# Three-layer mean-aggregation graph network with normalised residual and edge-weight matrix product

A Trainium2 kernel in raw Bass, and a series of changes to it. Each change is traced through the code, then its result is given.

The 3125 nodes are held as 25 tiles of 125 rows, and each of three layers multiplies the tiles by `wn` for messages and by `ws` for the node's own term. The Vector engine builds one-hot tiles from which the Tensor engine sums `counts`, and `aggregate` multiplies `counts` by the high and low halves of `messages` into the `agg` banks; `make_h` scales by `inv_deg` and adds the own term. Between layers the Tensor engine transposes each tile into `turn[0]`, the Scalar engine keeps it, and it travels through `feat_t` in DRAM. In the last layer the Vector engine adds `x` and normalises, the Tensor engine multiplies by `w1` into `mix`, and `finish` adds, normalises and hands `res_sb` to the Pool queue for storing. Counting semaphores order all of this, `Steps` makes the Vector engine wait for its own results, and a final check sets `general`, which selects a slower general path.

## The inputs

The reference program's inputs, by name, type and shape:

~~~text
x: float32 [3125, 256]
src: int32 [53125]
dst: int32 [53125]
edge_weight: float32 [53125]
L0_gnn_W_self: float32 [3, 256, 256]
L0_gnn_W_neigh: float32 [3, 256, 256]
L0_gnn_bias: float32 [3, 256]
~~~

## The kernel

This version passes the check below. Parts that the changes do not touch are left out, as marked.

~~~python
from contextlib import ExitStack
import concourse.bass as bass
from concourse import mybir
ALU = mybir.AluOpType
ACT = mybir.ActivationFunctionType
AX = mybir.AxisListType
F32 = mybir.dt.float32
F16 = mybir.dt.float16
BF16 = mybir.dt.bfloat16
I32 = mybir.dt.int32
N = 3125
D = 256
E = 53125
LAYERS = 3
NP = 125
NT = N // NP
G5 = 5
NG = N // G5
GT = NG // NT
WIN = 128
ROWS = E // NP
KT = D // 128
LO = 2048.0
CHUNKS = (7, 6, 6, 6)
CW = max(CHUNKS)
STARTS = [sum(CHUNKS[:c]) for c in range(len(CHUNKS))]
BANKS = (4, 3, 3, 3, 3, 3, 3, 3)
BANK_STARTS = [sum(BANKS[:u]) for u in range(len(BANKS))]
NB_TILE = len(BANKS)
NB_ROW = G5 * NB_TILE
NC_ROW = G5 * len(CHUNKS)
BUILD_SUMS = 22
EARLY_BANKS = 4
GW = 56
GH = GW // 2
GS = 7
NL = 9
LW = 15 * NL
EPS = 1e-5
MAGIC = 12582912.0
HI_MAX = 60000.0
SLOTS = 3
def before(v, period, slots):
    if v >= slots:
        return v - slots
    last = (period - 1) - ((period - 1 - v) % slots)
    return last - period
def after(engine, sem, count):
    if isinstance(count, int) and count <= 0:
        return
    engine.wait_ge(sem, count)
class Steps:
    def __init__(self, engine, sem):
        self.engine, self.sem, self.base, self.start, self.k = engine, sem, 0, 0, 0
    def row(self, j, per):
        self.start, self.k = self.base + per * j, 0
    def end_rows(self, per):
        assert self.k == per, (self.k, per)
        self.base += G5 * per
        self.start, self.k = self.base, 0
    def __call__(self, instruction):
        instruction.then_inc(self.sem, 1)
        self.k += 1
        self.engine.wait_ge(self.sem, self.start + self.k)
    def done(self):
        self.base += self.k
        self.start, self.k = self.base, 0
def build(nc, x, pairs, dst, heads, ew, w_self, w_neigh, bias, bias_cols, out, feat_t, g_feat, g_matrix):
    with ExitStack() as ctx:
        def sb(name, shape, dt):
            return ctx.enter_context(nc.sbuf_tensor(name, shape, dt))
        def ps(name, shape):
            return ctx.enter_context(nc.psum_tensor(name, shape, F32))
        def sem(name):
            return ctx.enter_context(nc.semaphore(name))
# ... lines 76 to 111 left out
        def area(base, k, n, view=tmp):
            return view[:, base:base + k * n].rearrange("p (k n) -> p k n", k=k)
# ... lines 114 to 131 left out
        win_v, win_q = work[0:GW, 712:712 + WIN], work[0:GW, 840:840 + WIN]
        factor = work[:, 712:712 + D].bitcast(BF16).rearrange("p (q f) -> p q f", q=2)
        turned = work[:, 968:968 + 3 * GW].rearrange("p (q g) -> p q g", q=3)
        hot_j = work[:, 1136:1136 + 5 * GW // 2].bitcast(BF16).rearrange("p (g j) -> p g j", j=5)
        parts = hot_mem[:, 2552:2552 + 15 * GW].bitcast(BF16).rearrange("p (q g j) -> p q g j", q=3, j=5)
        part = work[:, 1696:1696 + GW // 2].bitcast(BF16)
        ut_sb = work[:, 0:2 * D].rearrange("p (q k n) -> p q k n", q=2, k=KT)[:, :, :, 0:NP]
        res_sb = work[0:NP, 512:512 + 2 * D].rearrange("p (q f) -> p q f", q=2)
        agg = [ps(f"agg{q}", [128, 512]) for q in range(3)]
        own = [ps(f"own{q}", [128, 512]) for q in range(2)]
        turn = [ps(f"turn{q}", [128, 512]) for q in range(2)]
        mix = ps("mix", [128, 512])
        built = [turn[1], mix]
        msg = [own[1], agg[0], own[0], agg[1]]
        rows_in, heads_in = sem("rows_in"), sem("heads_in")
        found_in, win_in, win_w_in = sem("found_in"), sem("win_in"), sem("win_w_in")
        bias_in, bias_row_in, wn_in, ws_in = sem("bias_in"), sem("bias_row_in"), sem("wn_in"), sem("ws_in")
        feat_loaded = [sem(f"feat_loaded{q}") for q in range(G5)]
        x_turned_stored = [sem(f"x_turned_stored{q}") for q in range(G5)]
        feat_stored = [sem(f"feat_stored{q}") for q in range(SLOTS)]
# ... lines 152 to 171 left out
        x_tiles = x.rearrange("(r p b) f -> r p b f", r=G5, p=NP)
        out_tiles = out.rearrange("(r p b) f -> r p b f", r=G5, p=NP)
        self_w = w_self.rearrange("l (k p) n -> l p k n", p=128)
        neigh_w = w_neigh.rearrange("l (k p) n -> l p k n", p=128)
        def wide_slot(q):
            return feat_in[:, q, :] if q < SLOTS else feat_out[:, (2, 0)[q - SLOTS], :]
        def h_of(layer, b):
            return rest[:, 1, :] if layer == 2 and b % G5 == 4 else h_sb[:, b % G5 % 2, :]
        def halves(slot):
            return slot[:, 0:KT * NP].rearrange("p (k n) -> p k n", k=KT)
        def out_slot(q):
            return feat_out[:, q, 0:KT * NP].rearrange("p (k n) -> p k n", k=KT)
        per_row = [len([b for b in range(G5) if b % SLOTS == q]) for q in range(SLOTS)]
        def nth(n, j, b):
            if b < 0:
                j, b = j - 1, b + G5
            return per_row[b % SLOTS] * (G5 * n + j) + b // SLOTS + 1
        def loaded(n, j, b):
            if n % 2:
                return per_row[b % SLOTS] * (G5 * (n // 2) + j) + b // SLOTS + 1 + G5 * ((n + 1) // 2)
            return (per_row[b] * G5 * (n // 2) if b < SLOTS else 0) + G5 * ((n + 1) // 2) + j + 1
        def rows(engine, body):
            body(0)
            with engine.Fori(1, G5) as j:
                body(j)
        def gen(base, n, view=tmp):
            return view[:, base:base + n]
# ... lines 199 to 224 left out
        def _(sp):
            sp.dma_start(heads_i, heads.rearrange("(a r) -> a r", a=1).broadcast_to([NP, ROWS])
                         ).then_inc(heads_in, 16)
            sp.dma_start(bias_t[:, :, :], bias_cols).then_inc(bias_in, 16)
            sp.dma_start(wn[:, :, :], neigh_w[0]).then_inc(wn_in, 16)
            sp.dma_start(ws[:, :, :], self_w[0]).then_inc(ws_in, 16)
            def load_x(j, b):
                after(sp, feat_read, G5 * j + b - G5 + 1)
                sp.dma_start(wide_slot(b)[0:NP, :], x_tiles[j, :, b, :]).then_inc(feat_loaded[b], 16)
            def store_x(j):
                for b in range(G5):
                    sp.wait_ge(xt_kept, G5 * j + b + 1)
                    sp.dma_start(feat_t[0, G5 * j + b], x_turned[:, b, :]).then_inc(x_turned_stored[b], 16)
                    if j + 1 < G5:
                        load_x(j + 1, b)
            for b in range(G5):
                load_x(0, b)
            for j in range(G5):
                store_x(j)
            def load_features(layer, n):
                def load(j):
                    if n == 1:
                        for q in range(G5 if j == 0 else 0):
                            sp.wait_ge(x_turned_stored[q], 16 * G5)
                    elif n % 2 == 0:
                        for q in range(SLOTS):
                            sp.wait_ge(feat_stored[q], 16 * per_row[q] * (G5 * (layer - 1) + j + 1))
                    for b in range(G5):
                        q, slot = b % SLOTS, feat_in[:, b % SLOTS, :]
                        if n % 2 == 0:
                            q, slot = b, wide_slot(b)
                            if j > 0:
                                sp.wait_ge(feat_read, NT * n + G5 * (j - 1) + b + 1)
                            elif b < SLOTS:
                                sp.wait_ge(feat_read, NT * n + before(b, G5, SLOTS) + 1)
                            else:
                                out_q = (2, 0)[b - SLOTS]
                                sp.wait_ge(feat_stored[out_q], 16 * per_row[out_q] * G5 * layer)
                        elif j == 0 and b < SLOTS:
                            sp.wait_ge(feat_read, NT * n - G5 + b + 1)
                        else:
                            sp.wait_ge(feat_read, NT * n + G5 * j + before(b, G5, SLOTS) + 1)
                        sp.dma_start(slot[:, 0:KT * NP], feat_t[layer, G5 * j + b]).then_inc(feat_loaded[q], 16)
                        if n == 5:
                            if j == 0 and b < SLOTS:
                                sp.wait_ge(feat_read, NT * n)
                                sp.wait_ge(feat_stored[b], 16 * per_row[b] * G5 * (LAYERS - 1))
                            after(sp, h_ok, 2 * NT + G5 * j + before(b, G5, SLOTS) + 1)
                            sp.dma_start(feat_out[0:NP, b % SLOTS, :], x_tiles[j, :, b, :]
                                         ).then_inc(x_loaded[b % SLOTS], 16)
                for j in range(G5):
                    load(j)
            for layer in range(LAYERS):
                if layer:
                    load_features(layer, 2 * layer)
                    sp.wait_ge(feat_read, 2 * NT * layer)
                    sp.dma_start(ws[:, :, :], self_w[layer]).then_inc(ws_in, 16)
                load_features(layer, 2 * layer + 1)
                if layer + 1 < LAYERS:
                    sp.wait_ge(feat_read if layer else msg_ok, NT * (2 * layer + 1))
                    sp.dma_start(wn[:, :, :], neigh_w[layer + 1]).then_inc(wn_in, 16)
        @block.gpsimd
        def _(pool):
            nc.gpsimd.memset(ident[:, :], 0.0).then_inc(pool_step, 1)
            nc.gpsimd.iota(thr_i, pattern=[[NG, 5]], base=0, channel_multiplier=G5).then_inc(constants, 1)
            nc.gpsimd.iota(ramp, pattern=[[1, NP], [0, CW]], base=0, channel_multiplier=0,
# ... lines 291 to 295 left out
            nc.gpsimd.memset(square[:, :], 0.0).then_inc(range_seen, 1)
            pool.wait_ge(rows_at, 1)
            for t in range(5):
                nc.gpsimd.indirect_dma_start(
# ... lines 300 to 312 left out
            def see_tile(layer, j, b):
# ... lines 314 to 316 left out
                tile = messages[:, G5 * j + b, 0:D]
                nc.gpsimd.tensor_tensor(square[:, :], tile, tile, ALU.mult).then_inc(range_seen, 1)
                pool.wait_ge(range_seen, at + 3)
                nc.gpsimd.tensor_tensor(squares[:, :], squares[:, :], square[:, :], ALU.add).then_inc(range_seen, 1)
            def see_range(layer):
                def row(j):
                    for b in range(G5):
                        see_tile(layer, j, b)
                rows(pool, row)
            nc.gpsimd.memset(lo_scale, LO).then_inc(pool_step, 1)
            pool.wait_ge(pool_step, 2)
            def low(j):
# ... lines 329 to 337 left out
            nc.gpsimd.iota(ramp_d, pattern=[[1, D]], base=0, channel_multiplier=0,
                           allow_small_or_imprecise_dtypes=True).then_inc(late_ok, 1)
            pool.dma_start(bias_row, bias[LAYERS - 1:LAYERS, :].broadcast_to([NP, D])).then_inc(bias_row_in, 16)
            see_range(1)
            pool.wait_ge(bias_row_in, 16)
            def store_out(j, b):
                j, b = (j - 1, b + G5) if b < 0 else (j, b)
                pool.wait_ge(res_ok, G5 * j + b + 1)
                pool.dma_start(out_tiles[j, :, b, :], res_sb[:, b % 2, :]).then_inc(out_stored[b % 2], 16)
# ... lines 347 to 361 left out
            def general_path():
                nc.gpsimd.iota(g_ramp, pattern=[[1, N]], base=0, channel_multiplier=0,
                               allow_small_or_imprecise_dtypes=True).then_inc(g_const, 1)
                nc.gpsimd.iota(g_part, pattern=[[0, 1]], base=0, channel_multiplier=1).then_inc(g_const, 1)
                nc.gpsimd.memset(g_zero, 0.0).then_inc(g_zeroed, 1)
                pool.wait_ge(g_zeroed, 1)
                nc.gpsimd.memset(g_rows[:, D:D + 1], 1.0).then_inc(g_const, 1)
                nc.gpsimd.memset(g_c[:, 31:32], 0.0).then_inc(g_carried, 1)
                with pool.Fori(0, ROWS) as r:
                    pool.wait_ge(g_w_in, r * 16 + 16)
                    pool.wait_ge(g_idx_ok, r + 1)
                    pool.wait_ge(g_carried, r + 1)
                    nc.gpsimd.tensor_tensor(g_c[:, 31:32], g_zero[:, 0:1], g_zero[:, 0:1], ALU.add
                                            ).then_inc(g_carried, 1)
                    nc.gpsimd.indirect_dma_start(
                        out=g_matrix, out_offset=bass.IndirectOffsetOnAxis(ap=g_idx[:, 0:1], axis=0),
                        in_=g_w, in_offset=None, bounds_check=D * D - 1, oob_is_err=False).then_inc(g_scat, 16)
                for layer in range(LAYERS):
                    with pool.Fori(0, ROWS) as r:
                        pool.wait_ge(g_got, r + (layer * ROWS + 1))
                        pool.wait_ge(g_carried, r + ((layer + 1) * ROWS + 1))
                        nc.gpsimd.tensor_tensor(g_c[:, 31:32], g_zero[:, 0:1], g_zero[:, 0:1], ALU.add
                                                ).then_inc(g_carried, 1)
                        nc.gpsimd.indirect_dma_start(
                            out=g_rows[:, 0:D], out_offset=None, in_=x if layer == 0 else g_feat[layer - 1],
                            in_offset=bass.IndirectOffsetOnAxis(ap=g_idx[:, 0:1], axis=0),
                            bounds_check=N - 1, oob_is_err=False).then_inc(g_hot_rows, 16)
            if_general(pool, general_path)
        @block.tensor
        def _(pe):
            pe.wait_ge(constants, 3)
            pe.wait_ge(wn_in, 16)
            def first_messages(j):
                def message(j, b):
# ... lines 396 to 424 left out
            ins.then_inc(keys_turned, 1)
            pe.wait_ge(keys_kept, 4)
            def count(j, b, g):
                k = max(k for k in range(NB_TILE) if BANK_STARTS[k] <= g)
                u, at = b * NB_TILE + k, (g - BANK_STARTS[k]) * NP
                if g in STARTS:
                    pe.wait_ge(hot_ok, NC_ROW * j + b * len(CHUNKS) + STARTS.index(g) + 1)
                if at == 0:
                    after(pe, kept, NB_ROW * j + before(u, NB_ROW, 2) + 1)
# ... lines 434 to 443 left out
            def turn_h(layer, j, b):
                t = NT * layer + G5 * j + b
                pe.wait_ge(h_ok, t + 1)
                after(pe, ht_kept, t)
                for k in range(KT):
                    ins = nc.tensor.transpose(turn[0][:, k * NP:(k + 1) * NP],
                                              h_of(layer, b)[:, k * 128:(k + 1) * 128], ident[0:NP, 0:NP])
                ins.then_inc(h_turned, 1)
            def aggregate(layer):
                n = 2 * layer + 1
                def mix_h(j, b):
                    t = G5 * j + b
                    pe.wait_ge(ht_kept, 2 * NT + t + 1)
                    after(pe, out_ok, t)
                    for k in range(KT):
                        ins = nc.tensor.matmul(mix[0:NP, 0:D], ut_sb[:, b % G5 % 2, k, :], w1[:, k, :],
                                               start=(k == 0), stop=(k == KT - 1))
                    ins.then_inc(mixed, 1)
# ... lines 462 to 476 left out
                def row(j, build=False, edges=False, scattering=False):
                    for b in range(G5):
# ... lines 479 to 485 left out
                        for q in range(NT):
                            if not lagged and q in (0, 4):
                                pe.wait_ge(lo_ok, NT * (layer + 1) - (3 if q == 0 else 0))
                            ins = nc.tensor.matmul(agg[b % 3][0:NP, :], counts[:, G5 * q + b, bass.ds(j * NP, NP)],
                                                   messages[:, q, :], start=(q == 0), stop=(q == NT - 1))
                            if q == NT - 1:
                                ins.then_inc(agg_ok, 1)
                            if q == 6:
                                pe.wait_ge(feat_loaded[b % SLOTS], 16 * loaded(n, j, b))
                                after(pe, read, base + G5 * j + before(b, G5, 2) + 1)
                                for k in range(KT):
# ... lines 497 to 509 left out
                            while build and g < GT and g * BUILD_SUMS < (q + 1) * GT:
                                count(j + 1, b, g)
                                g += 1
                pe.wait_ge(ws_in, 16 * (layer + 1))
                if layer == 0:
                    row(0, build=True)
# ... lines 516 to 523 left out
                    row(3, edges=True, scattering=True)
                    row(4, scattering=True)
                else:
                    rows(pe, row)
                if layer == 2:
                    mix_h(G5, -2)
                    turn_h(2, G5, -1)
                    mix_h(G5, -1)
                    pe.wait_ge(checks_ok, 1)
                    nc.tensor.matmul(turn[1][0:1, 0:2], small[:, 45:46], small[:, 43:45], start=True, stop=True
                                     ).then_inc(checked, 1)
            def messages_of(layer):
                n = 2 * layer
                pe.wait_ge(wn_in, 16 * (layer + 1))
                def row(j):
                    first = isinstance(j, int) and j == 0
                    for b in range(G5):
                        if first and b == 0:
                            pe.wait_ge(h_ok, NT * layer - 1)
                        if first and b == 2:
                            turn_h(layer - 1, G5, -1)
                        pe.wait_ge(feat_loaded[b], 16 * loaded(n, j, b))
                        after(pe, rest_ok, NT * layer + G5 * j + before(b, G5, 4) + 1)
                        for k in range(KT):
                            ins = nc.tensor.matmul(msg[b % 4][0:NP, 0:D], halves(wide_slot(b))[:, k, :],
                                                   wn[:, k, :], start=(k == 0), stop=(k == KT - 1))
                        ins.then_inc(feat_read, 1)
                rows(pe, row)
# ... lines 552 to 557 left out
            def general_path():
                pe.wait_ge(g_const, 3)
                with pe.Fori(0, ROWS) as r:
                    pe.wait_ge(g_key_ok, r + 1)
                    nc.tensor.transpose(turn[0][0:NP, 0:NP], g_keys, ident[0:NP, 0:NP]).then_inc(g_keys_t, 1)
                pe.wait_ge(g_in, 32)
                banks = agg + own + turn + [mix]
                for layer in range(LAYERS):
                    with pe.Fori(0, ROWS) as r:
                        pe.wait_ge(g_hot_rows, r * 16 + 16 * (layer * ROWS + 1))
                        pe.wait_ge(g_hot_ok, r + (layer * ROWS + 1))
                        for t in range(NT):
                            if t >= len(banks):
                                pe.wait_ge(g_added, r * NT + (layer * ROWS * NT + t - len(banks) + 1))
                            nc.tensor.matmul(banks[t % len(banks)][0:NP, 0:D + 1], g_hot[:, t * NP:(t + 1) * NP],
                                             g_rows, start=True, stop=True).then_inc(g_summed, 1)
                    pe.wait_ge(g_in, 32 + 32 * (layer + 1))
                    with pe.Fori(0, NT) as t:
                        at = t + (NT * layer + 1)
                        pe.wait_ge(g_tile_in, at * 32)
                        pe.wait_ge(g_mean_ok, at)
                        for q, side in enumerate((g_h, g_mean)):
                            for k in range(KT):
                                ins = nc.tensor.transpose(agg[0][:, (2 * q + k) * NP:(2 * q + k + 1) * NP],
                                                          side[:, k * 128:(k + 1) * 128], ident[0:NP, 0:NP])
                        ins.then_inc(g_turned, 1)
                        pe.wait_ge(g_kept, at if layer < 2 else t * 2 + (2 * NT + 1))
                        for q in range(4):
                            ins = nc.tensor.matmul(own[0][0:NP, 0:D], g_t[:, q, :], (ws, wn)[q // 2][:, q % 2, :],
                                                   start=(q == 0), stop=(q == 3))
                        ins.then_inc(g_prod, 1)
                        if layer == 2:
                            pe.wait_ge(g_unit, t + 1)
                            for k in range(KT):
                                ins = nc.tensor.transpose(agg[0][:, k * NP:(k + 1) * NP],
                                                          g_mean[:, k * 128:(k + 1) * 128], ident[0:NP, 0:NP])
                            ins.then_inc(g_turned, 1)
                            pe.wait_ge(g_kept, t * 2 + (2 * NT + 2))
                            for k in range(KT):
                                ins = nc.tensor.matmul(own[1][0:NP, 0:D], g_t[:, k, :], w1[:, k, :],
                                                       start=(k == 0), stop=(k == 1))
                            ins.then_inc(g_prod, 1)
            if_general(pe, general_path)
        @block.scalar
        def _(act):
            act.dma_start(rows_a, dst[0:E].rearrange("(p n) -> p n", n=ROWS)).then_inc(rows_in, 16)
            act.dma_start(rows_b, dst[1:E + 1].rearrange("(p n) -> p n", n=ROWS)).then_inc(rows_in, 16)
            def hi_of(layer, j, b):
                nc.scalar.activation(messages[:, G5 * j + b, 0:D], msg[b % 4][0:NP, 0:D], ACT.Copy).then_inc(hi_ok, 1)
            def first_row(j):
                def hi(j, b):
# ... lines 609 to 611 left out
                for b in range(G5):
                    tile = G5 * j + b
                    act.wait_ge(feat_read, tile + 1)
                    after(act, x_turned_stored[b], 16 * j)
                    after(act, msg_ok, tile - G5 + 1)
# ... lines 617 to 626 left out
            for bank, keys in ((own, key_src), (turn, key_dst)):
                nc.scalar.activation(keys[:, 0:4 * NP].rearrange("p (t g) -> p t g", t=4),
                                     bank[0][:, :].rearrange("p (t g) -> p t g", g=WIN)[:, :, 0:NP],
                                     ACT.Copy).then_inc(keys_kept, 1)
                nc.scalar.activation(keys[:, 4 * NP:NG], bank[1][:, 0:NP], ACT.Copy).then_inc(keys_kept, 1)
            act.wait_ge(bias_in, 16)
            act.wait_ge(win_w_in, 16)
            act.wait_ge(lo_ok, NT)
# ... lines 635 to 645 left out
            def keep_h(layer, j, b):
                j, b = (j - 1, b + G5) if b < 0 else (j, b)
                q, t = b % SLOTS, NT * layer + G5 * j + b
                act.wait_ge(h_turned, t + 1)
                after(act, feat_stored[q], 16 * (nth(layer, j, b) - 1))
                for k in range(KT):
                    ins = nc.scalar.activation(out_slot(q)[:, k, :], turn[0][:, k * NP:(k + 1) * NP], ACT.Relu,
                                               bias=bias_t[:, layer, k:k + 1])
                ins.then_inc(ht_kept, 1)
                act.wait_ge(ht_kept, t + 1)
                act.dma_start(feat_t[layer + 1, G5 * j + b], feat_out[:, q, 0:KT * NP]
                              ).then_inc(feat_stored[q], 16)
            def keep_both(j):
                for b in range(G5):
# ... lines 660 to 670 left out
            def keep_hi(layer):
                act.wait_ge(agg_ok, NT * layer)
                act.wait_ge(range_seen, 2 * NT * layer + 2)
                def row(j):
                    for b in range(G5):
                        act.wait_ge(feat_read, 2 * NT * layer + G5 * j + b + 1)
                        hi_of(layer, j, b)
                        if isinstance(j, int) and b == 1:
                            keep_h(layer - 1, G5, -1)
                rows(act, row)
            keep_hi(1)
            def keep_row(j):
                for b in range(G5):
                    if not (isinstance(j, int) and j == 0 and b == 0):
                        keep_h(1, j, b - 1)
# ... lines 686 to 698 left out
            def row(j):
                for b in range(G5):
# ... lines 701 to 704 left out
                    nc.scalar.activation(ut_sb[:, b % 2, :, :],
                                         turn[0][:, 0:KT * NP].rearrange("p (k n) -> p k n", k=KT),
                                         ACT.Copy).then_inc(ht_kept, 1)
                    if not (isinstance(j, int) and b == 0):
                        root(root2_ok, 19, var2_ok, t)
            rows(act, row)
            root(root2_ok, 19, var2_ok, NT)
            def general_path():
                act.dma_start(g_bias, bias.rearrange("(a l) d -> a (l d)", a=1).broadcast_to([NP, LAYERS * D])
                              ).then_inc(g_in, 16)
                act.wait_ge(g_zeroed, 1)
                for half in range(2):
                    act.dma_start(g_matrix.rearrange("(p n) a -> p (n a)", n=1024)[:, half * 512:half * 512 + 512],
                                  g_zero[0:64, :]).then_inc(g_cleared, 16)
                act.wait_ge(g_cleared, 32)
                with act.Fori(0, ROWS) as r:
                    act.dma_start(g_pair, pairs[bass.ds(r * NP, NP), :]).then_inc(g_pair_in, 16)
                    act.dma_start(g_w, ew[bass.ds(r * NP, NP)].rearrange("(p a) -> p a", a=1)).then_inc(g_w_in, 16)
                    act.wait_ge(g_scat, r * 16 + 16)
                act.dma_start(w1, g_matrix.rearrange("(k p n) a -> p k (n a)", k=KT, p=128)).then_inc(g_in, 16)
                for layer in range(LAYERS):
                    with act.Fori(0, ROWS) as r:
                        act.dma_start(g_pair, pairs[bass.ds(r * NP, NP), :]).then_inc(g_pair_in, 16)
                        act.wait_ge(g_added, (r + (layer * ROWS + 1)) * NT)
                    act.dma_start(wn[:, :, :], neigh_w[layer]).then_inc(g_in, 16)
                    act.dma_start(ws[:, :, :], self_w[layer]).then_inc(g_in, 16)
                    feat = x if layer == 0 else g_feat[layer - 1]
                    to = out if layer == LAYERS - 1 else g_feat[layer]
                    with act.Fori(0, NT) as t:
                        act.dma_start(g_h, feat[bass.ds(t * NP, NP), :]).then_inc(g_tile_in, 16)
                        act.dma_start(g_x, x[bass.ds(t * NP, NP), :]).then_inc(g_tile_in, 16)
                        for q in range(2 if layer == 2 else 1):
                            act.wait_ge(g_turned, t + (NT * layer + 1) if layer < 2 else t * 2 + (2 * NT + 1 + q))
                            n = 4 if q == 0 else 2
                            nc.scalar.activation(g_t[:, 0:n, :],
                                                 agg[0][:, 0:n * NP].rearrange("p (q n) -> p q n", q=n),
                                                 ACT.Copy).then_inc(g_kept, 1)
                            if layer == 2:
                                act.wait_ge(g_var, t * 2 + (1 + q))
                                nc.scalar.activation(g_c[:, 8:9], g_c[:, 7:8], ACT.Sqrt, bias=small[:, 40:41]
                                                     ).then_inc(g_root, 1)
                        act.wait_ge(g_st_ok, t + (NT * layer + 1))
                        act.dma_start(to[bass.ds(t * NP, NP), :], g_st).then_inc(g_stored, 16)
                        act.wait_ge(g_stored, t * 16 + 16 * (NT * layer + 1))
                act.wait_ge(g_stored, 16 * NT * LAYERS)
            if_general(act, general_path)
        @block.vector
        def _(dve):
# ... lines 753 to 756 left out
            step(v.memset(small[:, 40:41], EPS))
            dve.wait_ge(heads_in, 16)
            step(v.tensor_copy(heads_f, heads_i))
            for t in range(5):
                step(v.tensor_scalar(junk, heads_f, thr[:, t:t + 1], 0.0, ALU.is_lt, ALU.add,
                                     accum_out=cnt[:, t:t + 1]))
            step(v.tensor_scalar(head_row, cnt, 1.0, 0.0, ALU.subtract, ALU.max))
            v.tensor_copy(row_i, head_row).then_inc(rows_at, 1)
            dve.wait_ge(rows_in, 32)
            step(v.tensor_tensor(junk, rows_a, rows_b, ALU.is_gt))
            step(v.tensor_reduce(small[:, 41:42], junk, AX.X, ALU.max))
            def first_rest(j, b):
                tile = G5 * j + b
                dve.wait_ge(hi_ok, tile + 1)
                v.tensor_tensor(rest_all[:, tile, :], msg[b % 4][0:NP, 0:D], messages[:, tile, 0:D],
                                ALU.subtract).then_inc(rest_ok, 1)
            def first_rests(j):
                for b in range(G5):
                    first_rest(j, b)
# ... lines 776 to 781 left out
            step(v.scalar_tensor_tensor(out=head_row, in0=head_row, scalar=float(NP), in1=fine,
                                        op0=ALU.mult, op1=ALU.add))
            v.tensor_copy(start_i, head_row).then_inc(windows_at, 1)
            def split(layer, tile, b):
                dve.wait_ge(hi_ok, NT * layer + tile + 1)
                after(dve, lo_ok, NT * layer + tile - b + before(b, G5, 2) + 1)
                v.tensor_tensor(rest[:, b % 2, :], msg[b % 4][0:NP, 0:D], messages[:, tile, 0:D],
                                ALU.subtract).then_inc(rest_ok, 1)
                dve.wait_ge(rest_ok, NT * layer + tile + 1)
                v.tensor_scalar(messages[:, tile, D:2 * D], rest[:, b % 2, :], LO, None, ALU.mult).then_inc(lo_ok, 1)
            def split_rows(layer):
                dve.wait_ge(agg_ok, NT * layer)
                dve.wait_ge(h_ok, NT * layer)
                def row(j):
                    for b in range(G5):
                        split(layer, G5 * j + b, b)
# ... lines 798 to 821 left out
            step(v.scalar_tensor_tensor(out=vd, in0=vd, scalar=1.0, in1=va, op0=ALU.add, op1=ALU.mult))
            v.tensor_scalar(vd, vd, 1.0, None, ALU.subtract).then_inc(keys_ok, 1)
            step(v.scalar_tensor_tensor(out=slot_j, in0=jd, scalar=1.0, in1=va, op0=ALU.add, op1=ALU.mult))
            step(v.tensor_copy(win_s[:, :], f_src[:, 0, :]))
            step(v.tensor_scalar(win_j[:, :], slot_j[:, 0, :], 1.0, None, ALU.subtract))
            dve.wait_ge(keys_kept, 4)
            def degree_of(t, j):
                step(v.tensor_scalar(no_use, slot_j[:, t, :], float(j + 1), 0.0, ALU.is_equal, ALU.add,
                                     accum_out=degree[:, G5 * t + j:G5 * t + j + 1]))
            def make_hot(j, w, degrees=False):
                b, c = divmod(w, len(CHUNKS))
                n = CHUNKS[c]
                after(dve, summed, NB_ROW * j + 2 * (w - 2) + 2)
                for q, keys in enumerate((key_src, key_dst)):
                    ins = v.tensor_tensor(
                        hot[:, w % 2, q, 0:NP * n].rearrange("p (v n) -> p v n", n=n), ramp[:, :, 0:n],
                        keys[:, bass.ds(j * NP + b * GT + STARTS[c], n)].unsqueeze(1).broadcast_to([128, NP, n]),
                        ALU.is_equal)
                ins.then_inc(hot_ok, 1)
                if degrees:
                    for i in range(c, G5, len(CHUNKS)):
                        degree_of(b, i)
            for w in range(NC_ROW):
                make_hot(0, w, degrees=True)
            step(v.tensor_scalar(inv_deg[:, :], degree[:, :], 1.0, None, ALU.max))
            step(v.reciprocal(inv_deg[:, :], inv_deg[:, :]))
            step(v.scalar_tensor_tensor(out=inv_deg[:, :], in0=degree[:, :], scalar=0.0, in1=inv_deg[:, :],
                                        op0=ALU.is_gt, op1=ALU.mult))
            step.done()
            def make_h(layer, j, b):
                t = NT * layer + G5 * j + b
                dve.wait_ge(agg_ok, t + 1)
                agg_sb = rest[:, 0, :]
                step(v.tensor_scalar(agg_sb, agg[b % 3][0:NP, D:2 * D], 1.0 / LO, None, ALU.mult))
                step(v.tensor_tensor(agg_sb, agg_sb, agg[b % 3][0:NP, 0:D], ALU.add))
                after(dve, h_turned, NT * layer + G5 * j + before(b, G5, 2) + 1)
                return v.scalar_tensor_tensor(out=h_of(layer, b), in0=agg_sb,
                                              scalar=inv_deg[:, bass.ds(G5 * j + b, 1)], in1=own[b % 2][0:NP, 0:D],
                                              op0=ALU.mult, op1=ALU.add)
            def row0(j, last=False):
                step.row(j, 2 * G5)
                for b in range(G5):
                    for w in range(4 * b + 2, 4 * b + 6):
                        if w < NC_ROW:
                            make_hot(j + 1, w)
                        elif not last:
                            make_hot(j + 2, w - NC_ROW)
                    make_h(0, j, b).then_inc(h_ok, 1)
# ... lines 870 to 897 left out
            def make_factor(g):
                after(dve, scattered, g - 1)
                v.tensor_scalar(factor[:, g % 2, :], ramp_d, turned[:, 1, g:g + 1], None,
                                ALU.is_equal).then_inc(factor_ok, 1)
# ... lines 902 to 945 left out
            def norm(value, at, t, var, root):
                step(v.bn_stats(small[:, at:at + 6], value))
                v.memset(small[:, 60:61], 0.0)
                v.bn_aggr(small[:, at + 6:at + 8], small[:, at:at + 6]).then_inc(var, 1)
                dve.wait_ge(root, t + 1)
                step(v.reciprocal(small[:, at + 9:at + 10], small[:, at + 8:at + 9]))
            def nth2(j, b):
                return (3, 2)[b % 2] * j + b // 2 + 1
            def finish(j, b):
                j, b = (j - 1, b + G5) if b < 0 else (j, b)
                t = G5 * j + b
                r = res_sb[:, b % 2, :]
                dve.wait_ge(mixed, t + 1)
                after(dve, out_stored[b % 2], 16 * (nth2(j, b) - 1))
                v.tensor_tensor(r, h_of(2, b), mix[0:NP, 0:D], ALU.add).then_inc(out_ok, 1)
                dve.wait_ge(out_ok, t + 1)
                norm(r, 12, t, var2_ok, root2_ok)
                v.tensor_scalar(r, r, small[:, 18:19], small[:, 21:22], ALU.subtract, ALU.mult).then_inc(res_ok, 1)
            def row2(j):
                step.row(j, 7 * G5)
                if not isinstance(j, int):
                    step.start = step.start - 2
                for b in range(G5):
                    t = G5 * j + b
                    make_h(2, j, b).then_inc(own_read, 1)
                    dve.wait_ge(own_read, t + 1)
                    z = h_of(2, b)
                    dve.wait_ge(xb_ok, t + 1)
                    step(v.tensor_tensor(z, z, feat_out[0:NP, b % SLOTS, :], ALU.add))
                    norm(z, 0, t, var_ok, root_ok)
                    v.tensor_scalar(z, z, small[:, 6:7], small[:, 9:10], ALU.subtract, ALU.mult).then_inc(h_ok, 1)
                    if not (isinstance(j, int) and b == 0):
                        finish(j, b - 1)
# ... lines 979 to 982 left out
            step.start = step.base
            dve.wait_ge(range_seen, 2 * NT * LAYERS + 2)
            step(v.tensor_reduce(small[:, 42:43], squares[:, :], AX.X, ALU.add))
            step(v.tensor_scalar(small[:, 42:43], small[:, 42:43], HI_MAX * HI_MAX, None, ALU.is_lt))
            step(v.scalar_tensor_tensor(out=small[:, 43:44], in0=small[:, 41:42], scalar=1.0,
                                        in1=small[:, 42:43], op0=ALU.add, op1=ALU.subtract))
            step(v.tensor_reduce(small[:, 44:45], degree[:, :], AX.X, ALU.add))
            v.memset(small[:, 45:46], 1.0).then_inc(checks_ok, 1)
            finish(G5, -1)
            dve.wait_ge(checked, 1)
            step(v.tensor_scalar(small[0:1, 46:47], turn[1][0:1, 1:2], float(E), None, ALU.not_equal))
            step(v.tensor_scalar(small[0:1, 47:48], turn[1][0:1, 0:1], 0.0, None, ALU.is_gt))
            step(v.tensor_tensor(small[0:1, 46:47], small[0:1, 46:47], small[0:1, 47:48], ALU.max))
            v.tensor_copy(general[0:1, 0:1], small[0:1, 46:47]).then_inc(general_ok, 1)
            def general_path():
                dve.wait_ge(g_const, 3)
                one = Steps(dve, g_step)
                one(v.tensor_copy(g_c[:, 0:1], g_part))
                one(v.tensor_scalar(g_later, g_ramp[:, 0:NP], g_c[:, 0:1], None, ALU.is_gt))
                one.done()
                per = 7
                with dve.Fori(0, ROWS) as r:
# ... lines 1005 to 1011 left out
                    one(v.scalar_tensor_tensor(out=g_c[:, 5:6], in0=g_c[:, 5:6], scalar=-float(D * D),
                                               in1=g_c[:, 3:4], op0=ALU.add, op1=ALU.mult))
                    v.tensor_scalar(g_keys, g_zero[:, 0:NP], g_c[:, 5:6], None, ALU.add).then_inc(g_key_ok, 1)
                    dve.wait_ge(g_keys_t, r + 1)
                    one(v.scalar_tensor_tensor(out=g_same, in0=turn[0][0:NP, 0:NP], scalar=g_c[:, 5:6], in1=g_later,
# ... lines 1017 to 1020 left out
                    dve.wait_ge(g_step2, r + 1)
                    v.tensor_scalar(g_idx, g_c[:, 10:11], float(D * D), None, ALU.add).then_inc(g_idx_ok, 1)
                assert one.k == per
                one.base += ROWS * per
# ... lines 1025 to 1032 left out
                for layer in range(LAYERS):
                    one(v.memset(g_sum, 0.0))
                    one.done()
                    with dve.Fori(0, ROWS) as r:
# ... lines 1037 to 1039 left out
                        one(v.tensor_copy(g_c[:, 1:2], g_pair[:, 0:1]))
                        v.tensor_scalar(g_hot, g_ramp, g_c[:, 1:2], None, ALU.is_equal).then_inc(g_hot_ok, 1)
                        banks = agg + own + turn + [mix]
                        for t in range(NT):
# ... lines 1044 to 1050 left out
                    with dve.Fori(0, NT) as t:
# ... lines 1052 to 1055 left out
                        one(v.reciprocal(g_c[:, 3:4], g_c[:, 2:3]))
                        v.tensor_scalar(g_mean, g_sum[:, t, 0:D], g_c[:, 3:4], None, ALU.mult).then_inc(g_mean_ok, 1)
                        dve.wait_ge(g_prod, at if layer < 2 else t * 2 + (2 * NT + 1))
                        one(v.tensor_tensor(g_st, own[0][0:NP, 0:D], g_bias[:, layer * D:(layer + 1) * D], ALU.add))
                        if layer < 2:
                            v.tensor_scalar(g_st, g_st, 0.0, None, ALU.max).then_inc(g_st_ok, 1)
                        else:
                            dve.wait_ge(g_tile_in, at * 32)
# ... lines 1064 to 1076 left out
_OUT = (N, D)
def kernel(x, src, dst, edge_weight, L0_gnn_W_self, L0_gnn_W_neigh, L0_gnn_bias):
# ... lines 1079 to 1096 left out
    args = [nc.dram_tensor(k, v.shape, mybir.dt.from_np(v.dtype), kind="ExternalInput").ap()
            for k, v in arrays.items()]
    out = nc.dram_tensor("out", _OUT, F32, kind="ExternalOutput").ap()
    feat_t = nc.dram_tensor("feat_t", (LAYERS, NT, 128, KT * NP), F32, kind="Internal").ap()
    g_feat = [nc.dram_tensor(f"g_feat{q}", (N, D), F32, kind="Internal").ap() for q in range(LAYERS - 1)]
    g_matrix = nc.dram_tensor("g_matrix", (D * D, 1), F32, kind="Internal").ap()
# ... lines 1103 to 1105 left out
~~~

## The check

Each version is built for the chip and then run in the instruction-level simulator with its race detector on. The run must end, and the outputs must be finite and agree with the reference within bounds. A version can fail by a data race (a PSUM bank conflict among them), a semaphore race, a deadlock, NaN or inf, wrong values, a read of memory that it has not written, or a refusal by the build. The simulator fills memory that was never written with NaN and refuses most reads of bytes that still belong to an earlier tile.

## Change 1, to the kernel above

~~~diff
--- before.py
+++ after.py
@@ -994,6 +994,7 @@
             step(v.tensor_scalar(small[0:1, 47:48], turn[1][0:1, 0:1], 0.0, None, ALU.is_gt))
             step(v.tensor_tensor(small[0:1, 46:47], small[0:1, 46:47], small[0:1, 47:48], ALU.max))
             v.tensor_copy(general[0:1, 0:1], small[0:1, 46:47]).then_inc(general_ok, 1)
+            finish(G5, -1)
             def general_path():
                 dve.wait_ge(g_const, 3)
                 one = Steps(dve, g_step)
~~~

The change adds a second `finish(G5, -1)` call on the Vector engine, after `general_ok` is incremented. Two things are to be checked: whether the repeated writes to `res_sb[:, 0, :]` are ordered against the Pool queue's store of the last tile, and whether the extra increments of `out_ok`, `var2_ok` and `res_ok` leave every wait on them and on `root2_ok` correct.

`finish(G5, -1)` resolves to j = 4, b = 4, t = 24, so `r` is `res_sb[:, 0, :]`. `nth2(4, 4)` is 12 + 2 + 1 = 15, and `after(dve, out_stored[b % 2], 16 * (nth2(j, b) - 1))` asks for 224, the count of the fourteen earlier stores from this slot. The first call raises `res_ok` to 25, which lets `store_out` begin the fifteenth store; it reads the slot and brings `out_stored[0]` to 240 when done.

The second call asks for 224 again, which is already met. Between the calls the Vector queue waits only for `checked` and its own steps, and neither follows that store. Its `v.tensor_tensor(r, ...)` can therefore overwrite the slot while the store reads it, and unnormalised sums can reach `out`.

On the other engines the printed waits on `out_ok` end at 24 and those on `res_ok` at 25, so counts of 26 release nothing early there. The second call's own `dve.wait_ge(out_ok, t + 1)` asks for 25, which the first add already supplied, so its `bn_stats` does not wait for the repeated add, a second fault. The second `norm` finds `root2_ok` at 25 and reuses the root of the same values. The write to `res_sb`, which stands ahead of that `out_ok` wait, is the first race.

Verdict: it fails with a data race.

Result: the version failed with a data race.

~~~text
RaceCondition: Single-core race (core 0)
WRITE(hot) without proper synchronization with prior op READ(hot) that updates out_stored0 to 240, but this WRITE only waited on out_stored0 >= 224. The prior op is SDMA packets on SWDGE queue 0 (qPoolDynamic) engines 0,1,2,3,4,5,6,7,8,9,10,11,12,13,14,15 (#36 on engine 0).
Prior Instruction I-1162 :  PL DMACopy wait:S[res_ok]>=25 out=[dt.float32@out_set+641024:[[1280, 125], [1, 256]]] in=[dt.float32@hot_set+512:[[1750, 125], [1, 256]]] queue=qPoolDynamic mode=Copy oob_is_err=True cce_op=AluOpType.bypass single_packet=False ant_dge_precooked=False  update:S[out_stored0]+=16
[cut]
~~~

## Change 2, to the kernel above

~~~diff
--- before.py
+++ after.py
@@ -40,6 +40,7 @@
 MAGIC = 12582912.0
 HI_MAX = 60000.0
 SLOTS = 3
+WINDOWS_AT = 10
 def before(v, period, slots):
     if v >= slots:
         return v - slots
@@ -135,6 +136,7 @@
         hot_j = work[:, 1136:1136 + 5 * GW // 2].bitcast(BF16).rearrange("p (g j) -> p g j", j=5)
         parts = hot_mem[:, 2552:2552 + 15 * GW].bitcast(BF16).rearrange("p (q g j) -> p q g j", q=3, j=5)
         part = work[:, 1696:1696 + GW // 2].bitcast(BF16)
+        rest_of = [rest[:, 0, :], rest[:, 1, :], work[0:NP, 1276:1276 + D]]
         ut_sb = work[:, 0:2 * D].rearrange("p (q k n) -> p q k n", q=2, k=KT)[:, :, :, 0:NP]
         res_sb = work[0:NP, 512:512 + 2 * D].rearrange("p (q f) -> p q f", q=2)
         agg = [ps(f"agg{q}", [128, 512]) for q in range(3)]
@@ -237,10 +239,18 @@
                     sp.dma_start(feat_t[0, G5 * j + b], x_turned[:, b, :]).then_inc(x_turned_stored[b], 16)
                     if j + 1 < G5:
                         load_x(j + 1, b)
-            for b in range(G5):
+            load_x(0, 0)
+            sp.dma_start(wn[:, :, :], neigh_w[0]).then_inc(wn_in, 16)
+            for b in range(1, G5):
                 load_x(0, b)
+            sp.dma_start(bias_t[:, :, :], bias_cols).then_inc(bias_in, 16)
+            sp.dma_start(ws[:, :, :], self_w[0]).then_inc(ws_in, 16)
             for j in range(G5):
                 store_x(j)
+            def store_h(layer, tile):
+                q = tile % G5 % SLOTS
+                sp.wait_ge(ht_kept, NT * layer + tile + 1)
+                sp.dma_start(feat_t[layer + 1, tile], feat_out[:, q, 0:KT * NP]).then_inc(feat_stored[q], 16)
             def load_features(layer, n):
                 def load(j):
                     if n == 1:
@@ -265,6 +275,10 @@
                         else:
                             sp.wait_ge(feat_read, NT * n + G5 * j + before(b, G5, SLOTS) + 1)
                         sp.dma_start(slot[:, 0:KT * NP], feat_t[layer, G5 * j + b]).then_inc(feat_loaded[q], 16)
+                        if n % 2 and layer + 1 < LAYERS and G5 * j + b >= 4:
+                            store_h(layer, G5 * j + b - 4)
+                        if n % 2 == 0 and (j, b) in ((0, 2), (1, 1)):
+                            store_h(layer - 1, NT - 2 + j)
                         if n == 5:
                             if j == 0 and b < SLOTS:
                                 sp.wait_ge(feat_read, NT * n)
@@ -281,6 +295,8 @@
                     sp.dma_start(ws[:, :, :], self_w[layer]).then_inc(ws_in, 16)
                 load_features(layer, 2 * layer + 1)
                 if layer + 1 < LAYERS:
+                    store_h(layer, NT - 4)
+                    store_h(layer, NT - 3)
                     sp.wait_ge(feat_read if layer else msg_ok, NT * (2 * layer + 1))
                     sp.dma_start(wn[:, :, :], neigh_w[layer + 1]).then_inc(wn_in, 16)
         @block.gpsimd
@@ -675,7 +691,7 @@
                     for b in range(G5):
                         act.wait_ge(feat_read, 2 * NT * layer + G5 * j + b + 1)
                         hi_of(layer, j, b)
-                        if isinstance(j, int) and b == 1:
+                        if isinstance(j, int) and b == 2:
                             keep_h(layer - 1, G5, -1)
                 rows(act, row)
             keep_hi(1)
@@ -760,8 +776,8 @@
             for t in range(5):
                 step(v.tensor_scalar(junk, heads_f, thr[:, t:t + 1], 0.0, ALU.is_lt, ALU.add,
                                      accum_out=cnt[:, t:t + 1]))
-            step(v.tensor_scalar(head_row, cnt, 1.0, 0.0, ALU.subtract, ALU.max))
-            v.tensor_copy(row_i, head_row).then_inc(rows_at, 1)
+                step(v.tensor_scalar(head_row[:, t:t + 1], cnt[:, t:t + 1], 1.0, 0.0, ALU.subtract, ALU.max))
+                v.tensor_copy(row_i[:, t:t + 1], head_row[:, t:t + 1]).then_inc(rows_at, 1)
             dve.wait_ge(rows_in, 32)
             step(v.tensor_tensor(junk, rows_a, rows_b, ALU.is_gt))
             step(v.tensor_reduce(small[:, 41:42], junk, AX.X, ALU.max))
~~~

The change adds Sync-queue loads of `wn`, `bias_t` and `ws`, adds `store_h` there, moves the leftover `keep_h`, and fills `row_i` by columns. Two things are to be checked: whether `wn_in` reaching 16 means that no load of `wn` is still in flight, and whether `feat_stored` counts still identify the stores their waiters need, given the store in `keep_h`.

The Sync queue already has a load of `wn` from `neigh_w[0]` among its first four, and the diff adds the same line after `load_x(0, 0)`. That call's `after` count is 0 - 5 + 1 = -4, so it does not wait, and both loads are issued with no wait between them. The Trainium skill's "DMA: Bandwidth & Descriptors" says that two DMAs on one queue are not ordered in their writes without a semaphore wait. `wn_in` at 16 can therefore stand while a load still writes `wn`.

Both loads carry equal values, so the overlap alone would not corrupt a chip's `wn`. The count could: 32 already satisfies `messages_of(1)` before `neigh_w[1]` has landed.

`keep_h` still stores each tile with 16 on `feat_stored[q]`, and `store_h` adds 16 for the same tile. A row of slot 0 yields 64 where waiters expect 32, a second fault. A third is `rows_at`, incremented five times against a wait for 1. `store_h` waits for `ht_kept` and `rows_at` follows `heads_in`, so the unguarded second `wn` load is met first.

Verdict: it fails with a data race.

Result: the version failed with a data race.

~~~text
RaceCondition: Single-core race (core 0)
WRITE(wn) without proper synchronization with prior op WRITE(wn) that updates wn_in to 16, but this WRITE only waited on wn_in >= 0. Both are SDMA packets (numbered per (queue, engine) ring, over the whole run, in the order their producers registered them): prior is packets on HWDGE queue of SP (qSPDynamicHW) engines 0,1,2,3,4,5,6,7,8,9,10,11,12,13,14,15 (#2 on engine 0); current is packets on HWDGE queue of SP (qSPDynamicHW) engines 0,1,2,3,4,5,6,7,8,9,10,11,12,13,14,15 (#5 on engine 0): same ring (engine 0), but no packet from #2 up to (not including) #5 carries DMB or WB, and a bit on the l [cut]
[cut]
~~~

## Change 3, to the kernel above

~~~diff
--- before.py
+++ after.py
@@ -828,6 +828,10 @@
             def degree_of(t, j):
                 step(v.tensor_scalar(no_use, slot_j[:, t, :], float(j + 1), 0.0, ALU.is_equal, ALU.add,
                                      accum_out=degree[:, G5 * t + j:G5 * t + j + 1]))
+            for t in range(2):
+                for j in range(G5):
+                    degree_of(t, j)
+            dve.wait_ge(keys_kept, 4)
             def make_hot(j, w, degrees=False):
                 b, c = divmod(w, len(CHUNKS))
                 n = CHUNKS[c]
@@ -838,9 +842,8 @@
                         keys[:, bass.ds(j * NP + b * GT + STARTS[c], n)].unsqueeze(1).broadcast_to([128, NP, n]),
                         ALU.is_equal)
                 ins.then_inc(hot_ok, 1)
-                if degrees:
-                    for i in range(c, G5, len(CHUNKS)):
-                        degree_of(b, i)
+                if degrees and w > 1 and w - 2 < 3 * G5:
+                    degree_of(2 + (w - 2) // G5, (w - 2) % G5)
             for w in range(NC_ROW):
                 make_hot(0, w, degrees=True)
             step(v.tensor_scalar(inv_deg[:, :], degree[:, :], 1.0, None, ALU.max))
~~~

The change computes the first ten `degree` columns before the first `make_hot` and spreads the other fifteen over calls `w = 2` to `16`, with another `keys_kept` wait. Two things are to be checked: whether all 25 columns of `degree` are written exactly once before `inv_deg` reads them, and whether the early writes to `no_use` touch no bytes that another engine still reads.

The new loops call `degree_of(t, j)` for t = 0, 1 and j = 0 to 4, which writes columns `G5 * t + j` = 0 to 9. In `make_hot` the test `w > 1 and w - 2 < 3 * G5` admits w = 2 to 16 of the 20 calls, and `degree_of(2 + (w - 2) // G5, (w - 2) % G5)` writes columns 10 to 24. All 25 are written once. Each goes through `step`, which waits on the Vector queue for its own increment, so all are complete before `inv_deg` reads `degree`. The total stays at 25 steps, so `step.base` keeps its value for later thresholds.

The first write to `no_use` now directly follows `dve.wait_ge(keys_kept, 4)`. In the kernel above it followed `make_hot(0, 0)`, whose `summed` count is 2 * (0 - 2) + 2 = -2, so `after` returned without waiting. No cross-engine wait lies between the two positions, and every call writes the same bytes, so no other engine's read loses its ordering. Columns of `degree` also move ahead of `summed` waits in `make_hot`, but in the printed code only Vector instructions name `degree`. The repeated `keys_kept` wait is already met, and `degree_of` waits only for Vector itself, so `hot_ok` still arrives.

Verdict: it passes the check.

Result: the version passed the check.
